# A change to a kernel

A Trainium2 kernel in raw Bass. Each change is traced through the code before it is run; then its result is given, and at the end why.

## The inputs

The reference program's inputs, by name, type and shape:

~~~text
x: float32 [3125, 128]
src: int32 [53125]
dst: int32 [53125]
L0_gnn_Mw: float32 [3, 128, 256]
L0_gnn_Mb: float32 [3, 128]
L0_gnn_Uw: float32 [3, 128, 1664]
L0_gnn_Ub: float32 [3, 128]
L0_gnn_bn_g: float32 [3, 128]
L0_gnn_bn_b: float32 [3, 128]
L0_gnn_mix_w: float32 [3, 128, 128]
L0_gnn_mix_b: float32 [3, 128]
L0_gnn_ln_g: float32 [3, 128]
L0_gnn_ln_b: float32 [3, 128]
~~~

## The kernel

This version passes the check below. Parts that the changes do not touch are left out, as marked.

~~~python
import math
import concourse.bass as bass
from concourse import mybir
from contextlib import ExitStack
FP32 = mybir.dt.float32
BF16 = mybir.dt.bfloat16
I32 = mybir.dt.int32
ALU = mybir.AluOpType
ACT = mybir.ActivationFunctionType
AX = mybir.AxisListType
P = 128
class Signal:
    def __init__(self, sem, per_layer, before=0):
        self.sem, self.per_layer, self.before = sem, per_layer, before
    def at(self, layer, k):
        return layer * self.per_layer + (self.before + k)
class Chain:
    def __init__(self, eng, sem):
        self.eng, self.sem, self.n = eng, sem, 0
    def step(self, ins):
        ins.then_inc(self.sem, 1)
        self.n += 1
    def wait(self):
        self.eng.wait_ge(self.sem, self.n)
    def restart(self):
        if self.n:
            self.wait()
            self.eng.sem_clear(self.sem)
            self.n = 0
def slot_plan(n_nodes, n_edges, n_tiles):
    mean = (n_edges - n_nodes) / n_nodes
    tail, law, beyond = 1.0, math.exp(-mean), []
    for k in range(4 * int(mean) + 64):
        tail -= law
        beyond.append(n_nodes * max(tail, 0.0))
        law *= mean / (k + 1)
    plan = []
    for t in range(n_tiles):
        most = 0.05 if t == 0 else P * t
        plan.append(next(k for k, b in enumerate(beyond) if b <= most))
    return [max(k, 8) for k in plan[::-1]], beyond
def ranks_over(beyond, n_nodes, k):
    if k >= len(beyond):
        return 0
    return math.ceil(beyond[k] + 2 * math.sqrt(beyond[k] * (1 - beyond[k] / n_nodes)))
def build(nc, x, src, dst, w_p, b_p, w_q, w_h, w_u, w_mix, v_cols, out):
    N, D = x.shape
    L = w_mix.shape[0]
    E = src.shape[0]
    T = -(-N // P)
    NP = T * P
    LAST = N - (T - 1) * P
    PADS = NP - N
    EP, EC = 125, E // 125
    HC = 25
    HCH = EC // HC
    assert EC == HC * HCH and HCH == 17
    PLAN, BEYOND = slot_plan(N, E, T)
    KW = PLAN[T - 1]
    LENT = PLAN[0]
    PLAN[T - 1] = KW - LENT
    assert PADS and PLAN[T - 1] > 0
    FEW = P - 16
    SHARED = {}
# ... lines 65 to 68 left out
    OWN_K = PLAN[T - 1]
# ... lines 70 to 91 left out
    NOV = -(-filled // P)
    OWN = {}
# ... lines 94 to 100 left out
    NL = T - 1 + len(SHARED[T - 1])
    STRIDE = HCH
    LEAD = STRIDE - 1
    WL = KW + LEAD
    NW = -(-(E // STRIDE + 1) // 16) * 16
    SHIFTS = [(16, KW), (8, KW + 7), (4, KW + 3), (2, KW + 1), (1, KW)]
    RW = D + KW + 4
    NODE, DEG, ARCS, START = (KW + i for i in range(4))
    BATCHES = [(0, 3), (3, 7), (7, 12), (12, 18), (18, T)]
    SP_LEN = STRIDE * (NW - 1) + WL
    BINS = -(-(KW + 4) // 4) * 4
    BB = BINS // 2
    assert BB * T <= 512
    GW = 4
    GROUPS, own_slots, shared_slots = [], [], []
    TOP_SHARED = len(SHARED[T - 1])
    EARLY = {6 + 2 * i: (lo, min(lo + GW, TOP_SHARED)) for i, lo in enumerate(range(0, TOP_SHARED, GW))}
    PLAN_T = PLAN[:T - 1] + [OWN_K]
    AT = range(T - 11, T - 3)
    WIDE = range(T - 7, T - 3)
    assert all(PLAN_T[t] - 1 >= (18 if t in WIDE else 16) for t in AT)
    AHEAD_OF = (0, 1, 3, 2)
# ... lines 123 to 148 left out
    NG = len(GROUPS)
    R = 14
    W = 2 * D + 1
# ... lines 152 to 158 left out
    AHEAD = [n for n, g in enumerate(GROUPS) if g[1] == -2]
    END = {tile_groups[t][-1]: t for t in range(T)}
    CLOSE = {tile_groups[t][-1]: t for t in range(T - 1)}
    FAR = T - 4
    SIZES = [3, 3] + [4] * ((T - 6) // 4) + [(T - 6) % 4] * ((T - 6) % 4 > 0)
    NC = len(SIZES)
    CH = [(T - sum(SIZES[:c + 1]), SIZES[c]) for c in range(NC)]
    SPANS = [(t, t + 4) for t in range(0, T - 5, 4)] + [(T - 5, T - 2), (T - 2, T - 1), (T - 1, T)]
    SPAN_OF = {hi - 1: (i, lo) for i, (lo, hi) in enumerate(SPANS)}
    chunk_of = {t: c for c, (t0, nt) in enumerate(CH) for t in range(t0, t0 + nt)}
    tiles_done = [sum(nt for _, nt in CH[:c]) for c in range(NC)]
    INV_N = 1.0 / N
    BN_EPS, LN_EPS, STD_EPS, SLOPE, DELTA = 1e-5, 1e-5, 1e-30, 0.01, 4.0
    ctx = ExitStack()
    with ctx:
        def sb(name, shape, dt=FP32):
            return ctx.enter_context(nc.sbuf_tensor(name, shape, dt))
        def sem(name):
            return ctx.enter_context(nc.semaphore(name))
        src_pad = nc.dram_tensor("src_pad", [SP_LEN], I32).ap()
        windows = nc.dram_tensor("windows", [NW, WL], I32).ap()
        rank_dram = nc.dram_tensor("rows_by_rank", [NP, RW], FP32).ap()
        p0_table = nc.dram_tensor("p_by_node", [NP, W], FP32).ap()
        p_table = nc.dram_tensor("p_by_rank", [NP, 2 * D], FP32).ap()
        wide = sb("wide_ident", [P, LAST + P])
        ident, shift = wide[:, LAST:], wide[:, 0:P]
# ... lines 185 to 218 left out
        amp = sb("amp", [P, T])
        att = sb("att", [P, T])
        x_r = sb("x_r", [P, T, D])
        hT = sb("hT", [P, NP])
# ... lines 223 to 226 left out
        G = sb("G", [P, R, GW, W])
        G_flat = G[:, :, :, :].rearrange("p r k f -> p (r k f)")
        def carver(flat, size):
            taken = [0]
            def carve(n):
                at = taken[0]
                taken[0] += n
                assert taken[0] <= size
                return flat[:, at:at + n]
            return carve
# ... lines 237 to 268 left out
        w_u_sb = sb("w_u_sb", [P, 4, 3 * D])
        w_sum = sb("w_sum", [P, 3 * D])
        w_own = sb("w_own", [P, 3 * D])
# ... lines 272 to 298 left out
        aggT = sb("aggT", [P, 2, 4 * D])
        u_sb = sb("u_sb", [P, 2, D])
# ... lines 301 to 305 left out
        ps = ctx.enter_context(nc.psum_tensor("ps", [P, 8, 512], FP32))
# ... lines 307 to 318 left out
        def transfers(n):
            t = GROUPS[n][0]
            return 16 * sum(len(OWN[t, s]) + sum(p[:2] == (t, s) for p in PARTS) for s in shared_slots[n])
# ... lines 322 to 384 left out
        s_need = sem("chunks_needed")
        begun = Signal(sem("tiles_begun"), T - 1)
        summed = Signal(sem("tiles_summed"), T)
        lent_sums = Signal(sem("lent_sums_copied"), 1)
        lent_extremes = Signal(sem("lent_extremes_copied"), 1)
        lent_moved = Signal(sem("lent_rows_moved"), 1)
        mean_sq = Signal(sem("squared_means"), T)
        low_ready = Signal(sem("extremes_ready"), T)
        var_ready = Signal(sem("variance_ready"), T)
        std_ready = Signal(sem("deviation_ready"), T)
        agg_turned = Signal(sem("aggregates_turned"), T)
        agg_copied = Signal(sem("aggregates_copied"), T)
        z_done = Signal(sem("update_products"), T)
        z_copied = Signal(sem("update_first_part"), T)
        u_ready = Signal(sem("update_ready"), T)
        u_turned = Signal(sem("update_turned"), T)
        u_copied = Signal(sem("update_copied"), T)
        bn_scaled = Signal(sem("mix_weights_scaled"), 1)
        bn_ready = Signal(sem("bn_folded"), 1)
        bn_var = Signal(sem("bn_variance"), 1)
        s_bnlog = sem("bn_log")
        bn_sd = Signal(sem("bn_inverse_deviation"), 1)
        bias_ps = Signal(sem("mix_bias_product"), 1)
        bias_ready = Signal(sem("mix_bias_ready"), 1)
        mixed = Signal(sem("mixed"), NC)
# ... lines 410 to 433 left out
        def rows_out(c):
            return 16 * sum(CH[i][1] for i in range(c % 2, c + 1, 2))
        block = ctx.enter_context(nc.Block())
        def hot(t):
            return slice(t * P, (t + 1) * P)
        def cols(c):
            t0, nt = CH[c]
            return slice(t0 * P, (t0 + nt) * P)
        def mix_bank(l, c):
            return c % 2 * (6 if l < L - 1 else 4)
        def over_bins(ap):
            return ap.rearrange("p (q f) -> p q f", q=2)
        @block.sync
        def _(sp):
# ... lines 448 to 481 left out
            def of_layer(w, l):
                return w[l]
            def update_weights(l):
                sp.dma_start(w_u_sb[:, :, :], of_layer(w_u, l)).then_inc(s_wu, 16)
                sp.dma_start(w_q_sb[:, :], of_layer(w_q, l)).then_inc(s_wu, 16)
                sp.dma_start(w_h_sb[:, :], of_layer(w_h, l)).then_inc(s_wu, 16)
            def mix_weights(l):
                sp.dma_start(w_mix_sb[:, :], of_layer(w_mix, l)).then_inc(s_wa, 16)
                sp.dma_start(v_sb[:, :], of_layer(v_cols, l)).then_inc(s_wa, 16)
# ... lines 491 to 500 left out
            def shared_rows(l):
                sp.wait_ge(shared_in.sem, shared_in.at(l, 16 * NOV))
                if l == 0:
                    sp.wait_ge(s_firstp, 16 * NC)
                else:
                    sp.wait_ge(p_stored.sem, p_stored.at(l - 1, 16 * NC))
                for n, (t, _, _, _) in enumerate(GROUPS):
                    if not shared_slots[n]:
                        continue
                    if n >= R:
                        sp.wait_ge(dve_used.sem, dve_used.at(l, n - R + 1))
                        if l == 0:
                            sp.wait_ge(rank_kept.sem, rank_kept.at(l, kept_to[n - R]))
                    for i, s in enumerate(shared_slots[n]):
                        at = own_slots[n] + i
                        for lo, hi in OWN[t, s]:
                            sp.dma_start(G[lo:hi, n % R, at, 0:2 * D], p_table[t * P + lo:t * P + hi, :])\
                                .then_inc(brought[n].sem, 16)
                        for _, _, lo, hi, _, c, o in (p for p in PARTS if p[:2] == (t, s)):
                            sp.dma_start(G[lo:hi, n % R, at, 0:2 * D], shared[o:o + hi - lo, c, 0:2 * D])\
                                .then_inc(brought[n].sem, 16)
            for l in range(L - 1):
                sp.wait_ge(p_added.sem, p_added.at(l, 0))
                sp.dma_start(w_p_sb[:, :], w_p[l + 1]).then_inc(s_wc, 16)
                sp.dma_start(b_p_sb[:, :], b_p[l + 1:l + 2, :].to_broadcast([P, D])).then_inc(s_wc, 16)
                shared_rows(l)
                sp.wait_ge(z_done.sem, z_done.at(l, T))
                update_weights(l + 1)
                for c, (t0, nt) in enumerate(CH):
                    sp.wait_ge(p_copied.sem, p_copied.at(l, c + 1))
                    if 2 <= c <= NC - 2:
                        sp.wait_ge(p_stored.sem, p_stored.at(l, 16 * c))
                    sp.dma_start(p_table[t0 * P:(t0 + nt) * P, :].rearrange("(t p) f -> p t f", p=P),
                                 base[:, t0:t0 + nt, TOP:SQR + 1, :].rearrange("p t a d -> p t (a d)"))\
                        .then_inc(p_stored.sem, 16)
                sp.wait_ge(negpart.sem, negpart.at(l, NC))
                mix_weights(l + 1)
            shared_rows(L - 1)
            for c in (NC - 2, NC - 1):
                sp.wait_ge(f_out[c % 2], rows_out(c))
        @block.gpsimd
        def _(pool):
# ... lines 543 to 545 left out
            g.iota(digit_row[:, :, :], [[1, P], [0, 1]], base=0, channel_multiplier=0,
                   allow_small_or_imprecise_dtypes=True).then_inc(s_digrow, 1)
            pool.wait_ge(s_digrow, 1)
            pool.sem_inc(s_const, 1)
# ... lines 550 to 592 left out
            for b, (t0, t1) in enumerate(BATCHES):
                for t in range(t0, t1):
                    g.indirect_dma_start(win_i[:, t, :], None, windows,
                                         bass.IndirectOffsetOnAxis(ap=row_i[:, t:t + 1], axis=0),
                                         bounds_check=NW - 1, oob_is_err=False).then_inc(s_wing[b], 16)
            pool.wait_ge(s_info, 1)
            pool.wait_ge(s_xn, 32)
# ... lines 600 to 680 left out
        def _(pe):
            mm = nc.tensor.matmul
            cnt = ps[:, 0, 0:T]
            def count(b, first, last, cnt=cnt):
                for c in range(HC):
                    ins = mm(cnt, hot_lo[:, b, :, c], hot_hi[:, b, :, c],
                             start=first and c == 0, stop=last and c == HC - 1)
                return ins
# ... lines 689 to 713 left out
            for q in range(2):
                mm(ps[:, 2 + q, 0:BB * T], before_b[:, :], hb[:, q, :], start=True, stop=True)
                ins = mm(ps[:, 4 + q, 0:BB * T], ones_b[:, :], hb[:, q, :], start=True, stop=True)
            ins.then_inc(s_places, 1)
            pe.wait_ge(s_info, 1)
            pe.wait_ge(s_xn, 32)
            pe.wait_ge(s_wc, 32)
            for s in range(NC + 1):
                if s < NC:
# ... lines 723 to 725 left out
                    for i in range(nt):
                        ins = nc.tensor.transpose(ps[:, s % 2, i * D:(i + 1) * D], rows[:, t0 + i, 0:D], ident[:, :])
                    ins.then_inc(s_nT, 1)
                c = s - 1
                if c >= 0:
# ... lines 731 to 737 left out
                    for i in range(nt):
                        ins = mm(ps[:, 2 + c % 2, i * D:(i + 1) * D], uT[:, hot(t0 + i)], w_p_sb[:, :],
                                 start=False, stop=i == nt - 1)
                    ins.then_inc(s_np, 1)
            pe.wait_ge(s_idx, 1)
            nc.tensor.transpose(ps[0:T, 4, 0:P], small[:, 3, :], ident[:, :]).then_inc(s_gT, 1)
            pe.wait_ge(s_most, 1)
            nc.tensor.transpose(ps[0:1, 5, 0:T], extra_t[:, :], ident[0:T, 0:T]).then_inc(s_mostT, 1)
            def project(l, c):
                t0, nt = CH[c]
                if c == 0:
                    pe.wait_ge(s_wc, 32 * (l + 2))
                pe.wait_ge(h_ready.sem, h_ready.at(l, c + 1))
                if c >= 2:
                    pe.wait_ge(p_added.sem, p_added.at(l, c - 1))
                for i in range(nt):
                    ins = mm(ps[:, 4 + c % 2, i * D:(i + 1) * D], hT[:, hot(t0 + i)], w_p_sb[:, :],
                             start=True, stop=True)
                ins.then_inc(p_ps.sem, 1)
            pe.wait_ge(s_xr, 16)
            pe.wait_ge(s_extra, 1)
            for s in range(NC + 1):
                if s < NC:
# ... lines 761 to 763 left out
                    for i in range(nt):
                        ins = nc.tensor.transpose(ps[:, s % 2, i * D:(i + 1) * D], x_r[:, t0 + i, :], ident[:, :])
                    ins.then_inc(s_xT, 1)
                if s >= 1:
                    project(-1, s - 1)
            def own_weights(l):
                pe.wait_ge(w_summed.sem, w_summed.at(l, 1))
                mm(ps[:, 5, 0:3 * D], w_q_sb[:, :], w_sum[:, :], start=True, stop=True).then_inc(w_turned.sem, 1)
            def weight_sums(l):
                pe.wait_ge(s_wc, 32 * (l + 2))
                pe.wait_ge(w_ready.sem, w_ready.at(l, 1))
                mm(ps[:, 5, 0:D], ones_d[:, :], w_p_sb[:, :], start=True, stop=True).then_inc(p_shift.sem, 1)
            def lend(l):
                if l < L - 1:
                    pe.wait_ge(p_low.sem, p_low.at(l, 1))
                pe.wait_ge(lent_sums.sem, lent_sums.at(l, 1))
                mm(ps[:, 5, 0:2 * D], shift[0:PADS, :], base[0:PADS, 0, S1:S2 + 1, :].rearrange("p a d -> p (a d)"),
                   start=True, stop=True)
                pe.wait_ge(lent_extremes.sem, lent_extremes.at(l, 1))
                for i, own in ((2, TOP), (3, LOW)):
                    mm(ps[:, 5, i * D:(i + 1) * D], shift[0:PADS, :], base[0:PADS, 0, own, :],
                       start=True, stop=False)
                    ins = mm(ps[:, 5, i * D:(i + 1) * D], ident[0:LAST, :], base[0:LAST, T - 1, own, :],
                             start=False, stop=True)
                ins.then_inc(lent_moved.sem, 1)
            def idle_products(count):
                for _ in range(count):
                    mm(ps[:, 6, :], ident[:, :], hT[:, 0:4 * D], start=True, stop=True)
            def centre_input(l, c):
                if c >= 2:
                    pe.wait_ge(normed.sem, normed.at(l, c - 1))
                mm(ps[:, 3 - c % 2, 0:CH[c][1] * D], centre[:, :], hT[:, cols(c)], start=True, stop=False)
            def give_input(c):
                t0, nt = CH[c]
                if c >= 2:
                    pe.wait_ge(f_done, tiles_done[c - 1])
                mm(ps[:, 6 + c % 2, 0:nt * D], ident[:, :], x_r[:, t0:t0 + nt, :].rearrange("p t d -> p (t d)"),
                   start=True, stop=False)
            def update_last(l):
                t, z = T - 1, ps[:, 4, 0:3 * D]
                parts = (ps[:, 1, 0:2 * D], ps[:, 0, 0:2 * D])
                pe.wait_ge(base_ready.sem, base_ready.at(l, NC))
                pe.wait_ge(u_ready.sem, u_ready.at(l, t))
                mm(z, hT[:, hot(t)], w_own[:, :], start=True, stop=False)
                pe.wait_ge(dve_used.sem, dve_used.at(l, tile_groups[t][-6] + 1))
                for c in range(2):
                    centre_input(l, c)
                idle_products(1)
                pe.wait_ge(dve_used.sem, dve_used.at(l, tile_groups[t][-5] + 1))
                idle_products(2)
                pe.wait_ge(dve_used.sem, dve_used.at(l, tile_groups[t][-4] + 1))
                idle_products(1)
                pe.wait_ge(dve_used.sem, dve_used.at(l, tile_groups[t][-3] + 1))
                idle_products(1)
                pe.wait_ge(dve_used.sem, dve_used.at(l, tile_groups[t][-2] + 1))
                idle_products(1)
                pe.wait_ge(agg_copied.sem, agg_copied.at(l, t))
                pe.wait_ge(low_ready.sem, low_ready.at(l, t + 1))
                for i in range(2):
                    ins = nc.tensor.transpose(parts[0][:, i * D:(i + 1) * D],
                                              agg[:, t % 2, i * D:(i + 1) * D], ident[:, :])
                ins.then_inc(half_turned.sem, 1)
                mm(ps[:, 6, 0:2 * D], ident[:, :], hT[:, 0:2 * D], start=True, stop=True)
                pe.wait_ge(std_ready.sem, std_ready.at(l, t + 1))
                for i in range(2):
                    ins = nc.tensor.transpose(parts[1][:, i * D:(i + 1) * D],
                                              agg[:, t % 2, (2 + i) * D:(3 + i) * D], ident[:, :])
                ins.then_inc(agg_turned.sem, 1)
                pe.wait_ge(half_copied.sem, half_copied.at(l, 1))
                for i in range(4):
                    if i == 2:
                        pe.wait_ge(agg_copied.sem, agg_copied.at(l, t + 1))
                    ins = mm(z, aggT[:, t % 2, i * D:(i + 1) * D], w_u_sb[:, i, :], start=False, stop=i == 3)
                ins.then_inc(z_done.sem, 1)
            def turn(l, t):
                pe.wait_ge(std_ready.sem, std_ready.at(l, t + 1))
                pe.wait_ge(low_ready.sem, low_ready.at(l, t + 1))
                if t >= 1:
                    pe.wait_ge(agg_copied.sem, agg_copied.at(l, t))
                for i in range(4):
                    ins = nc.tensor.transpose(ps[:, 2, i * D:(i + 1) * D],
                                              agg[:, t % 2, i * D:(i + 1) * D], ident[:, :])
                ins.then_inc(agg_turned.sem, 1)
            def update(l, t):
                z = ps[:, 4, 0:3 * D]
                if t == 0:
                    pe.wait_ge(w_ready.sem, w_ready.at(l, 1))
                if t == 0 or chunk_of[t] < chunk_of[t - 1]:
                    pe.wait_ge(base_ready.sem, base_ready.at(l, NC - chunk_of[t]))
                if t >= 1:
                    pe.wait_ge(u_ready.sem, u_ready.at(l, t))
                mm(z, hT[:, hot(t)], w_own[:, :], start=True, stop=False)
                pe.wait_ge(agg_copied.sem, agg_copied.at(l, t + 1))
                for i in range(4):
                    ins = mm(z, aggT[:, t % 2, i * D:(i + 1) * D], w_u_sb[:, i, :], start=False, stop=i == 3)
                ins.then_inc(z_done.sem, 1)
            def turn_update(l, t):
                pe.wait_ge(u_ready.sem, u_ready.at(l, t + 1))
                if t >= 1:
                    pe.wait_ge(u_copied.sem, u_copied.at(l, t))
                nc.tensor.transpose(ps[:, 7, 0:D], u_sb[:, t % 2, :], ident[:, :]).then_inc(u_turned.sem, 1)
            def rank_bounds():
                pe.wait_ge(s_sorted, 1)
                pe.wait_ge(agg_copied.sem, agg_copied.at(0, AT[-1] + 1))
                nc.tensor.transpose(ps[0:4, 2, 0:P], least_of[:, :], ident[:, :]).then_inc(s_leastT, 1)
                pe.wait_ge(s_least, 1)
                nc.tensor.transpose(ps[0:1, 2, P:P + 4], least_t[:, :], ident[0:4, 0:4]).then_inc(s_leastR, 1)
                pe.wait_ge(s_need, 1)
            def stage_a(l):
                own_weights(l)
                for t in range(T):
# ... lines 875 to 882 left out
                        if t >= 2:
                            turn_update(l, t - 2)
                        if t == FAR:
                            turn_update(l, t - 1)
                            update(l, t)
                            turn_update(l, t)
                    elif t < T - 1:
                        turn(l, t)
                        update(l, t)
                        turn_update(l, t)
                    else:
                        update_last(l)
                        turn_update(l, t)
                        idle_products(2 if l < L - 1 else 1)
                        if l == L - 1:
                            give_input(0)
                    if t == 1:
                        lend(l)
            def mix(l, c):
                w = CH[c][1] * D
                if c >= 2:
                    pe.wait_ge(biased.sem, biased.at(l, c - 1))
                mm(ps[:, mix_bank(l, c), 0:w], w_mix_bn[:, :], uT[:, cols(c)], start=True, stop=True).then_inc(mixed.sem, 1)
            def variances(l, c):
                w = CH[c][1] * D
                pe.wait_ge(csq.sem, csq.at(l, c + 1))
                if c >= 1:
                    pe.wait_ge(ln_log.sem, ln_log.at(l, c))
                mm(ps[:, 1, 0:w], ones_d[:, :], cb[:, 1, c % 2, 0:w], start=True, stop=True).then_inc(var_ps.sem, 1)
            def centre_rows(l, c):
                y = ps[:, 3 - c % 2, 0:CH[c][1] * D]
                pe.wait_ge(leaked.sem, leaked.at(l, c + 1))
                mm(y, centre[:, :], cb[:, 0, c % 2, 0:CH[c][1] * D], start=False, stop=True).then_inc(centred.sem, 1)
            def turn_rows(l, c):
                t0, nt = CH[c]
                y = ps[:, 6 + c % 2, 0:nt * D]
                pe.wait_ge(h_ready.sem, h_ready.at(l, c + 1))
                for i in range(nt):
                    ins = mm(y[:, i * D:(i + 1) * D], hT[:, hot(t0 + i)], ident[:, :], start=False, stop=i == nt - 1)
                ins.then_inc(f_turned, 1)
            def fold_bias(l):
                pe.wait_ge(bn_ready.sem, bn_ready.at(l, 1))
                mm(ps[:, 7, 0:1], w_mix_sb[:, :], mv[:, 6:7], start=True, stop=True).then_inc(bias_ps.sem, 1)
            def stage_b(l, next_layer):
                pe.wait_ge(bn_scaled.sem, bn_scaled.at(l, 1))
# ... lines 928 to 1008 left out
        def _(act):
# ... lines 1010 to 1012 left out
            for s in range(NC + 1):
                if s < NC:
                    act.wait_ge(s_nT, s + 1)
                    f(uT[:, cols(s)], ps[:, s % 2, 0:CH[s][1] * D], ACT.Copy).then_inc(s_nh, 1)
                c = s - 1
                if c >= 0:
# ... lines 1019 to 1023 left out
            def project(l, c):
                t0, nt = CH[c]
                act.wait_ge(p_added.sem, p_added.at(l, c + 1))
                f(base[:, t0:t0 + nt, SQR, :], base[:, t0:t0 + nt, TOP, :], ACT.Square).then_inc(p_copied.sem, 1)
            for s in range(NC + 2):
                if s < NC:
                    act.wait_ge(s_xT, s + 1)
                    f(hT[:, cols(s)], ps[:, s % 2, 0:CH[s][1] * D], ACT.Copy).then_inc(h_ready.sem, 1)
                if s >= 2:
                    project(-1, s - 2)
            act.wait_ge(s_rows, 1)
            act.wait_ge(s_const, 3)
            f(amp[:, :], deg_r[:, :], ACT.Ln, bias=two_c[:, 0:1]).then_inc(s_lnd, 1)
            def bases(l):
                act.wait_ge(p_copied.sem, p_copied.at(l, 0))
                for c, (t0, nt) in reversed(list(enumerate(CH))):
                    if l:
                        f(hT[:, cols(c)], hT[:, cols(c)], ACT.Identity, bias=neg_one[:, 0:1])
                    f(base[:, t0:t0 + nt, LOW, :], base[:, t0:t0 + nt, TOP, :], ACT.Copy)
                    for t in range(t0, t0 + nt):
                        ins = f(base[:, t, S1:S2 + 1, :], base[:, t, TOP:SQR + 1, :], ACT.Copy,
                                scale=self_w[:, t:t + 1])
                    ins.then_inc(base_ready.sem, 1)
            def keep_ranks(l, n):
                t, _, k0, _ = GROUPS[n]
                nk = own_slots[n]
                if n == tile_groups[2][0]:
                    act.wait_ge(shared_in.sem, shared_in.at(l, 16 * NOV))
                    f(shared_index[:, :, 0], shared[:, :, 2 * D], ACT.Copy).then_inc(s_skept, 1)
                if nk == 0:
                    return
                act.wait_ge(gathered[n % R].sem, gathered[n % R].at(l, slot_before[n]))
                kept = index[:, t:t + nk, k0] if n in AHEAD else index[:, t, k0:k0 + nk]
                f(kept, G[:, n % R, 0:nk, 2 * D], ACT.Copy).then_inc(rank_kept.sem, 1)
            def begin(l, t):
                n = tile_groups[t][0]
                act.wait_ge(gathered[n % R].sem, gathered[n % R].at(l, slot_before[n]))
                if n in brought:
                    act.wait_ge(brought[n].sem, brought[n].at(l, transfers(n)))
                if t:
                    act.wait_ge(low_ready.sem, low_ready.at(l, t))
                f(run, G[:, n % R, :, 0:2 * D], ACT.Copy)
                f(top, G[:, n % R, :, 0:D], ACT.Copy)
                f(low, G[:, n % R, :, 0:D], ACT.Copy).then_inc(begun.sem, 1)
            def square_mean(l, t):
                act.wait_ge(summed.sem, summed.at(l, t + 1))
                if t >= 2:
                    act.wait_ge(var_ready.sem, var_ready.at(l, t - 1))
                f(msq[:, t % 2, :], tot[:, t % 2, 0:D], ACT.Square, scale=rdeg[:, t:t + 1]).then_inc(mean_sq.sem, 1)
                if t == 0:
                    f(base[0:PADS, 0, S1:S2 + 1, :], tot[0:PADS, 0, :].rearrange("p (a d) -> p a d", d=D),
                      ACT.Copy).then_inc(lent_sums.sem, 1)
            def deviation(l, t):
                act.wait_ge(var_ready.sem, var_ready.at(l, t + 1))
                f(agg[:, t % 2, 2 * D:3 * D], agg[:, t % 2, 3 * D:4 * D], ACT.Sqrt,
                  bias=eps_std[:, 0:1]).then_inc(std_ready.sem, 1)
            def copy_turned(l, t):
                if t >= 2:
                    act.wait_ge(z_done.sem, z_done.at(l, t - 1))
                if t == T - 1:
                    act.wait_ge(half_turned.sem, half_turned.at(l, 1))
                    f(aggT[:, t % 2, 0:2 * D], ps[:, 1, 0:2 * D], ACT.Copy).then_inc(half_copied.sem, 1)
                    act.wait_ge(agg_turned.sem, agg_turned.at(l, t + 1))
                    f(aggT[:, t % 2, 2 * D:4 * D], ps[:, 0, 0:2 * D], ACT.Copy).then_inc(agg_copied.sem, 1)
                    return
                act.wait_ge(agg_turned.sem, agg_turned.at(l, t + 1))
                f(aggT[:, t % 2, :], ps[:, 2, :], ACT.Copy).then_inc(agg_copied.sem, 1)
            def copy_product(l, t):
                act.wait_ge(z_done.sem, z_done.at(l, t + 1))
                if t >= 2:
                    act.wait_ge(u_turned.sem, u_turned.at(l, t - 1))
                f(u_sb[:, t % 2, :], ps[:, 4, 0:D], ACT.Copy).then_inc(z_copied.sem, 1)
            def copy_update(l, t):
                if t == 0:
                    act.wait_ge(s_wa, 32 * (l + 1))
                act.wait_ge(u_turned.sem, u_turned.at(l, t + 1))
                f(uT[:, hot(t)], ps[:, 7, 0:D], ACT.Identity, bias=v_sb[:, 5:6]).then_inc(u_copied.sem, 1)
            def stage_a(l):
                bases(l)
                for n in range(NG + 3):
                    if l == 0 and n < NG:
                        keep_ranks(l, n)
                    if n < NG and GROUPS[n][1] == 0 and GROUPS[n][0] < T - 1:
                        begin(l, GROUPS[n][0])
# ... lines 1108 to 1135 left out
            def add_bias(l, c):
                w = CH[c][1] * D
                act.wait_ge(mixed.sem, mixed.at(l, c + 1))
                if c >= 2:
                    act.wait_ge(centred.sem, centred.at(l, c - 1))
                f(cb[:, 0, c % 2, 0:w], ps[:, mix_bank(l, c), 0:w], ACT.Identity, bias=mix_bias[:, 0:1]).then_inc(biased.sem, 1)
            def square_centred(l, c):
                w = CH[c][1] * D
                act.wait_ge(centred.sem, centred.at(l, c + 1))
                if c >= 2:
                    act.wait_ge(normed.sem, normed.at(l, c - 1))
                f(cb[:, 1, c % 2, 0:w], ps[:, 3 - c % 2, 0:w], ACT.Square).then_inc(csq.sem, 1)
            def log_variance(l, c):
                w = CH[c][1] * D
                act.wait_ge(var_ps.sem, var_ps.at(l, c + 1))
                f(cb[:, 1, c % 2, 0:w], ps[:, 1, 0:w], ACT.Ln, bias=eps_ln[:, 0:1]).then_inc(ln_log.sem, 1)
            def inverse_root(l, c):
                w = CH[c][1] * D
                act.wait_ge(ln_log.sem, ln_log.at(l, c + 1))
                f(cb[:, 1, c % 2, 0:w], cb[:, 1, c % 2, 0:w], ACT.Exp, scale=-0.5).then_inc(ln_sd.sem, 1)
            def exponential(l, c):
                w = CH[c][1] * D
                act.wait_ge(negpart.sem, negpart.at(l, c + 1))
                f(cb[:, 2, c % 2, 0:w], cb[:, 2, c % 2, 0:w], ACT.Exp).then_inc(expd.sem, 1)
            def final_deviation(c):
                nt = CH[c][1]
                act.wait_ge(f_var, c + 1)
                f(fsd[:, 0, c % 2, 0:nt], fmv[:, c % 2, 0:nt, 1], ACT.Ln, bias=eps_ln[:, 0:1]).then_inc(f_log, 1)
                act.wait_ge(f_log, c + 1)
                f(fsd[:, 0, c % 2, 0:nt], fsd[:, 0, c % 2, 0:nt], ACT.Exp, scale=-0.5).then_inc(f_sd, 1)
            def final_norm(c):
                act.wait_ge(f_shift, c + 1)
                if c >= 2:
                    act.wait_ge(f_out[c % 2], rows_out(c - 2))
                for i in range(CH[c][1]):
                    f(o_sb[:, c % 2, i * D:(i + 1) * D], ps[:, 6 + c % 2, i * D:(i + 1) * D], ACT.Identity,
                      scale=fsd[:, 0, c % 2, i:i + 1], bias=fsd[:, 1, c % 2, i:i + 1]).then_inc(f_done, 1)
            def stage_b(l, next_layer):
                act.wait_ge(bn_var.sem, bn_var.at(l, 1))
# ... lines 1175 to 1275 left out
        def _(dve):
            v = nc.vector
            ch = Chain(dve, s_dch)
            TT, TS, STT = v.tensor_tensor, v.tensor_scalar, v.scalar_tensor_tensor
# ... lines 1280 to 1283 left out
            def split(s0, s1):
                ch.step(TS(digits_of[:, 0, s0:s1, :], arcs[:, s0:s1, :], P - 1, None, ALU.bitwise_and))
                ch.step(TS(digits_of[:, 1, s0:s1, :], arcs[:, s0:s1, :], 7, None, ALU.logical_shift_right))
                ch.wait()
                for b in range(2):
                    ch.step(v.tensor_copy(digits_to[:, b, s0:s1, :], digits_of[:, b, s0:s1, :]))
                ch.wait()
            def hots(b, at):
                lo = digit_b[:, 0:1, bass.ds(at, HC)]
                hi = digit_b[:, 1:2, bass.ds(at, HC)]
                TT(hot_lo[:, b, :, :], digits[0:EP, :, :], lo.to_broadcast([EP, P, HC]), ALU.is_equal)
                TT(hot_hi[:, b, :, :], digits[0:EP, 0:T, :], hi.to_broadcast([EP, T, HC]),
                   ALU.is_equal).then_inc(s_digits, 1)
# ... lines 1297 to 1351 left out
            def win(i, t0, t1, w, o=0):
                return win_f[:, i, :].rearrange("p (t k) -> p t k", k=WL)[:, t0:t1, o:o + w]
            def per_node(ap, t0, t1, w):
                return ap[:, t0:t1].rearrange("p (t a) -> p t a", a=1).to_broadcast([P, t1 - t0, w])
            def shift_windows(b):
                t0, t1 = BATCHES[b]
                dve.wait_ge(s_wing[b], 16 * (t1 - t0))
                ch.step(v.tensor_copy(win(0, t0, t1, WL), win_i[:, t0:t1, :]))
                for i, (by, w) in enumerate(SHIFTS):
                    ch.wait()
                    ch.step(v.copy_predicated(win(0, t0, t1, w), per_node(bits_i[:, i, :], t0, t1, w),
                                              win(0, t0, t1, w, by)))
                ch.wait()
# ... lines 1365 to 1453 left out
            def project(l, c):
                t0, nt = CH[c]
                if c == 0:
                    dve.wait_ge(s_wc, 32 * (l + 2))
                dve.wait_ge(p_ps.sem, p_ps.at(l, c + 1))
                TT(base[:, t0:t0 + nt, TOP, :], ps[:, 4 + c % 2, 0:nt * D].rearrange("p (t d) -> p t d", d=D),
                   (b_p_low if l >= 0 else b_p_sb)[:, :].rearrange("p (t d) -> p t d", t=1).to_broadcast([P, nt, D]),
                   ALU.add).then_inc(p_added.sem, 1)
# ... lines 1462 to 1506 left out
            def order_slots():
                dve.wait_ge(rank_kept.sem, rank_kept.at(0, kept_to[tile_groups[AT[-1]][-1]]))
                A, B = sort_a, sort_b
# ... lines 1510 to 1514 left out
                def apart(x, y, above, below):
                    ch.step(TT(above, x, y, ALU.max))
                    ch.step(TT(below, x, y, ALU.min))
                    ch.wait()
# ... lines 1519 to 1542 left out
            def least_ranks():
                dve.wait_ge(s_leastT, 1)
                v.tensor_reduce(least_t[:, :], ps[0:4, 2, 0:P], AX.X, ALU.min).then_inc(s_least, 1)
# ... lines 1546 to 1604 left out
            def own_rows(l, n):
                t = GROUPS[n][0]
                if t == 0 or chunk_of[t] < chunk_of[t - 1]:
                    dve.wait_ge(base_ready.sem, base_ready.at(l, NC - chunk_of[t]))
                dve.wait_ge(dve_used.sem, dve_used.at(l, n + 1))
                ch.step(TT(run[:, 0, :], run[:, 0, :], base[:, t, S1:S2 + 1, :].rearrange("p a d -> p (a d)"), ALU.add))
                if t:
                    ch.step(TT(top[:, 0, :], top[:, 0, :], base[:, t, TOP, :], ALU.max))
                    ch.step(TT(low[:, 0, :], low[:, 0, :], base[:, t, LOW, :], ALU.min))
                ch.wait()
            def borrow(l):
                dve.wait_ge(base_ready.sem, base_ready.at(l, NC))
                dve.wait_ge(lent_moved.sem, lent_moved.at(l, 1))
                if l == 0:
                    dve.wait_ge(s_firstp, 16 * NC)
                rows = base[:, T - 1, S1:S2 + 1, :].rearrange("p a d -> p (a d)")
                ch.step(TT(rows, rows, ps[:, 5, 0:2 * D], ALU.add))
                for i, own, op in ((2, TOP, ALU.max), (3, LOW, ALU.min)):
                    rows = base[:, T - 1, own, :]
                    ch.step(TT(rows, rows, ps[:, 5, i * D:(i + 1) * D], op))
                ch.wait()
            def own_weights(l):
                dve.wait_ge(s_wu, 48 * (l + 1))
                TT(w_sum[:, :], w_u_sb[:, 0, :], w_u_sb[:, 1, :], ALU.add).then_inc(w_summed.sem, 1)
                dve.wait_ge(w_turned.sem, w_turned.at(l, 1))
                v.tensor_copy(w_own[:, D:3 * D], ps[:, 5, D:3 * D])
                TT(w_own[:, 0:D], ps[:, 5, 0:D], w_h_sb[:, :], ALU.add).then_inc(w_ready.sem, 1)
# ... lines 1632 to 1634 left out
                def of_tile(ap, t):
                    return ap[:, bass.ds(t, 1)]
                def of_base(i, k, t):
                    return base[:, bass.ds(t, 1), i:i + k, :].rearrange("p a k d -> p (a k d)")
# ... lines 1639 to 1683 left out
            def close(l, n):
# ... lines 1685 to 1690 left out
                sums = v.tensor_reduce(tot[:, t % 2, :], run.rearrange("p k f -> p f k"), AX.X, ALU.add)
                sums.then_inc(summed.sem, 1) if whole else ch.step(sums)
                most = v.tensor_reduce(agg[:, t % 2, 0:D], top.rearrange("p k d -> p d k"), AX.X, ALU.max)
                ch.step(most)
                least = v.tensor_reduce(agg[:, t % 2, D:2 * D], low.rearrange("p k d -> p d k"), AX.X, ALU.min)
                least.then_inc(low_ready.sem, 1) if ends else ch.step(least)
                if not ends:
                    ch.wait()
                if t == 0:
                    lend(l)
            def lend(l):
                most, least = agg[:, 0, 0:D], agg[:, 0, D:2 * D]
                v.tensor_copy(base[0:PADS, 0, TOP, :], most[0:PADS, :])
                v.tensor_copy(base[0:PADS, 0, LOW, :], least[0:PADS, :]).then_inc(lent_extremes.sem, 1)
                dve.wait_ge(lent_extremes.sem, lent_extremes.at(l, 1))
                TT(most, most, base[:, 0, TOP, :], ALU.max)
                TT(least, least, base[:, 0, LOW, :], ALU.min).then_inc(low_ready.sem, 1)
            def variance(l, t):
                dve.wait_ge(mean_sq.sem, mean_sq.at(l, t + 1))
                ch.step(STT(var[:, t % 2, :], tot[:, t % 2, D:2 * D], rdeg[:, t:t + 1], msq[:, t % 2, :],
                            ALU.mult, ALU.subtract))
                ch.wait()
                TS(agg[:, t % 2, 3 * D:4 * D], var[:, t % 2, :], 0.0, None, ALU.max).then_inc(var_ready.sem, 1)
            def combine(l, t):
                U, z = u_sb[:, t % 2, :], ps[:, 4, :]
                dve.wait_ge(z_copied.sem, z_copied.at(l, t + 1))
                ch.step(STT(U, z[:, D:2 * D], amp[:, t:t + 1], U, ALU.mult, ALU.add))
                ch.wait()
                STT(U, z[:, 2 * D:3 * D], att[:, t:t + 1], U, ALU.mult, ALU.add).then_inc(u_ready.sem, 1)
            def statistics(l, t):
                if t not in SPAN_OF:
                    return
                i, lo = SPAN_OF[t]
                dve.wait_ge(u_copied.sem, u_copied.at(l, t + 1))
                ch.step(v.bn_stats(bstats[:, i, :], uT[:, max(lo * P, PADS):(t + 1) * P]))
            def stage_a(l):
                own_weights(l)
                if l:
# ... lines 1729 to 1732 left out
                for n in range(NG + 3):
                    if n == 2 and l < L - 1:
                        dve.wait_ge(p_shift.sem, p_shift.at(l, 1))
                        STT(b_p_low[:, :], ps[:, 5, 0:D], -float(D), b_p_sb[:, :],
                            ALU.mult, ALU.add).then_inc(p_low.sem, 1)
                    if n < NG:
                        accumulate(l, n)
# ... lines 1740 to 1782 left out
            def leak(l, c):
                t_c = cb[:, 0, c % 2, 0:CH[c][1] * D]
                dve.wait_ge(biased.sem, biased.at(l, c + 1))
                STT(t_c, t_c, SLOPE, t_c, ALU.mult, ALU.max).then_inc(leaked.sem, 1)
            def norm(l, c):
                w = CH[c][1] * D
                dve.wait_ge(ln_sd.sem, ln_sd.at(l, c + 1))
                STT(hT[:, cols(c)], ps[:, 3 - c % 2, 0:w], v_sb[:, 3:4], cb[:, 1, c % 2, 0:w],
                    ALU.mult, ALU.mult).then_inc(normed.sem, 1)
            def negative_part(l, c):
                w = CH[c][1] * D
                dve.wait_ge(normed.sem, normed.at(l, c + 1))
                TS(cb[:, 2, c % 2, 0:w], hT[:, cols(c)], v_sb[:, 4:5], 0.0, ALU.add, ALU.min)\
                    .then_inc(negpart.sem, 1)
            def elu_plus_one(l, c):
                w = CH[c][1] * D
                dve.wait_ge(expd.sem, expd.at(l, c + 1))
                STT(hT[:, cols(c)], hT[:, cols(c)], beta_up[:, 0:1], cb[:, 2, c % 2, 0:w], ALU.add, ALU.max)\
                    .then_inc(h_ready.sem, 1)
            def final_statistics(c):
                nt = CH[c][1]
                dve.wait_ge(f_turned, c + 1)
                for i in range(nt):
                    ch.step(v.bn_stats(fstats[:, i, :], ps[:, 6 + c % 2, i * D:(i + 1) * D]))
                ch.wait()
                for i in range(nt):
                    ch.step(v.bn_aggr(fmv[:, c % 2, i, :], fstats[:, i, :]))
                ch.wait()
                dve.sem_inc(f_var, 1)
            def final_shift(c):
                nt = CH[c][1]
                dve.wait_ge(f_sd, c + 1)
                STT(fsd[:, 1, c % 2, 0:nt], fmv[:, c % 2, 0:nt, 0], -1.0, fsd[:, 0, c % 2, 0:nt],
                    ALU.mult, ALU.mult).then_inc(f_shift, 1)
# ... lines 1817 to 1900 left out
def kernel(x, src, dst, L0_gnn_Mw, L0_gnn_Mb, L0_gnn_Uw, L0_gnn_Ub, L0_gnn_bn_g, L0_gnn_bn_b,
# ... lines 1902 to 1906 left out
    L, D = Mw.shape[0], Mw.shape[1]
# ... lines 1908 to 1916 left out
    args = [nc.dram_tensor(f"in_{k}", a.shape, mybir.dt.from_np(a.dtype), kind="ExternalInput").ap()
            for k, a in arrays.items()]
    out = nc.dram_tensor("out_h", arrays["x"].shape, FP32, kind="ExternalOutput").ap()
# ... lines 1920 to 1923 left out
~~~

## The check

Each version is built for the chip and then run in the instruction-level simulator with its race detector on. The run must end, and the outputs must be finite and agree with the reference within bounds. A version can fail by a data race, a semaphore race, a deadlock, NaN or inf, wrong values, a read of memory that it has not written, or a refusal by the build. The simulator fills memory that was never written with NaN and refuses most reads of bytes that still belong to an earlier tile.

## Change 1, to the kernel above

~~~diff
--- before.py
+++ after.py
@@ -394,6 +394,7 @@
         std_ready = Signal(sem("deviation_ready"), T)
         agg_turned = Signal(sem("aggregates_turned"), T)
         agg_copied = Signal(sem("aggregates_copied"), T)
+        near_done = Signal(sem("update_products_for_amp"), 1)
         z_done = Signal(sem("update_products"), T)
         z_copied = Signal(sem("update_first_part"), T)
         u_ready = Signal(sem("update_ready"), T)
@@ -524,7 +525,7 @@
                 sp.dma_start(w_p_sb[:, :], w_p[l + 1]).then_inc(s_wc, 16)
                 sp.dma_start(b_p_sb[:, :], b_p[l + 1:l + 2, :].to_broadcast([P, D])).then_inc(s_wc, 16)
                 shared_rows(l)
-                sp.wait_ge(z_done.sem, z_done.at(l, T))
+                sp.wait_ge(u_turned.sem, u_turned.at(l, T))
                 update_weights(l + 1)
                 for c, (t0, nt) in enumerate(CH):
                     sp.wait_ge(p_copied.sem, p_copied.at(l, c + 1))
@@ -788,7 +789,7 @@
                 ins.then_inc(lent_moved.sem, 1)
             def idle_products(count):
                 for _ in range(count):
-                    mm(ps[:, 6, :], ident[:, :], hT[:, 0:4 * D], start=True, stop=True)
+                    mm(ps[:, 1, :], ident[:, :], hT[:, 0:4 * D], start=True, stop=True)
             def centre_input(l, c):
                 if c >= 2:
                     pe.wait_ge(normed.sem, normed.at(l, c - 1))
@@ -800,11 +801,12 @@
                 mm(ps[:, 6 + c % 2, 0:nt * D], ident[:, :], x_r[:, t0:t0 + nt, :].rearrange("p t d -> p (t d)"),
                    start=True, stop=False)
             def update_last(l):
-                t, z = T - 1, ps[:, 4, 0:3 * D]
+                t, near, far, plain = T - 1, ps[:, 4, 0:D], ps[:, 6, 0:D], ps[:, 7, 0:D]
                 parts = (ps[:, 1, 0:2 * D], ps[:, 0, 0:2 * D])
                 pe.wait_ge(base_ready.sem, base_ready.at(l, NC))
                 pe.wait_ge(u_ready.sem, u_ready.at(l, t))
-                mm(z, hT[:, hot(t)], w_own[:, :], start=True, stop=False)
+                mm(near, hT[:, hot(t)], w_own[:, D:2 * D], start=True, stop=False)
+                mm(far, hT[:, hot(t)], w_own[:, 2 * D:3 * D], start=True, stop=False)
                 pe.wait_ge(dve_used.sem, dve_used.at(l, tile_groups[t][-6] + 1))
                 for c in range(2):
                     centre_input(l, c)
@@ -823,7 +825,8 @@
                     ins = nc.tensor.transpose(parts[0][:, i * D:(i + 1) * D],
                                               agg[:, t % 2, i * D:(i + 1) * D], ident[:, :])
                 ins.then_inc(half_turned.sem, 1)
-                mm(ps[:, 6, 0:2 * D], ident[:, :], hT[:, 0:2 * D], start=True, stop=True)
+                pe.wait_ge(u_copied.sem, u_copied.at(l, t))
+                mm(plain, w_own[:, 0:D], hT[:, hot(t)], start=True, stop=False)
                 pe.wait_ge(std_ready.sem, std_ready.at(l, t + 1))
                 for i in range(2):
                     ins = nc.tensor.transpose(parts[1][:, i * D:(i + 1) * D],
@@ -833,8 +836,18 @@
                 for i in range(4):
                     if i == 2:
                         pe.wait_ge(agg_copied.sem, agg_copied.at(l, t + 1))
-                    ins = mm(z, aggT[:, t % 2, i * D:(i + 1) * D], w_u_sb[:, i, :], start=False, stop=i == 3)
+                    turned = aggT[:, t % 2, i * D:(i + 1) * D]
+                    ins = mm(near, turned, w_u_sb[:, i, D:2 * D], start=False, stop=i == 3)
+                    if i == 3:
+                        ins.then_inc(near_done.sem, 1)
+                    ins = mm(far, turned, w_u_sb[:, i, 2 * D:3 * D], start=False, stop=i == 3)
                 ins.then_inc(z_done.sem, 1)
+                for i in range(4):
+                    mm(plain, w_u_sb[:, i, 0:D], aggT[:, t % 2, i * D:(i + 1) * D], start=False, stop=False)
+                pe.wait_ge(z_copied.sem, z_copied.at(l, t + 1))
+                mm(plain, u_sb[:, t % 2, :], ident[:, :], start=False, stop=False)
+                pe.wait_ge(u_ready.sem, u_ready.at(l, t + 1))
+                mm(plain, u_sb[:, 1 - t % 2, :], ident[:, :], start=False, stop=True).then_inc(u_turned.sem, 1)
             def turn(l, t):
                 pe.wait_ge(std_ready.sem, std_ready.at(l, t + 1))
                 pe.wait_ge(low_ready.sem, low_ready.at(l, t + 1))
@@ -892,7 +905,6 @@
                         turn_update(l, t)
                     else:
                         update_last(l)
-                        turn_update(l, t)
                         idle_products(2 if l < L - 1 else 1)
                         if l == L - 1:
                             give_input(0)
@@ -1089,9 +1101,15 @@
                 act.wait_ge(agg_turned.sem, agg_turned.at(l, t + 1))
                 f(aggT[:, t % 2, :], ps[:, 2, :], ACT.Copy).then_inc(agg_copied.sem, 1)
             def copy_product(l, t):
-                act.wait_ge(z_done.sem, z_done.at(l, t + 1))
+                if t == T - 1:
+                    act.wait_ge(near_done.sem, near_done.at(l, 1))
+                else:
+                    act.wait_ge(z_done.sem, z_done.at(l, t + 1))
                 if t >= 2:
                     act.wait_ge(u_turned.sem, u_turned.at(l, t - 1))
+                if t == T - 1:
+                    f(u_sb[:, t % 2, :], ps[:, 4, 0:D], ACT.Copy, scale=amp[:, t:t + 1]).then_inc(z_copied.sem, 1)
+                    return
                 f(u_sb[:, t % 2, :], ps[:, 4, 0:D], ACT.Copy).then_inc(z_copied.sem, 1)
             def copy_update(l, t):
                 if t == 0:
@@ -1713,6 +1731,12 @@
                 TS(agg[:, t % 2, 3 * D:4 * D], var[:, t % 2, :], 0.0, None, ALU.max).then_inc(var_ready.sem, 1)
             def combine(l, t):
                 U, z = u_sb[:, t % 2, :], ps[:, 4, :]
+                if t == T - 1:
+                    dve.wait_ge(z_done.sem, z_done.at(l, t + 1))
+                    dve.wait_ge(u_turned.sem, u_turned.at(l, t))
+                    TS(u_sb[:, 1 - t % 2, :], ps[:, 6, 0:D], att[:, t:t + 1], None,
+                       ALU.mult).then_inc(u_ready.sem, 1)
+                    return
                 dve.wait_ge(z_copied.sem, z_copied.at(l, t + 1))
                 ch.step(STT(U, z[:, D:2 * D], amp[:, t:t + 1], U, ALU.mult, ALU.add))
                 ch.wait()
~~~

### Trace

1. Hunks in order.
- Adds `near_done`, 1 per layer.
- SP: the wait before `update_weights(l + 1)` moves from `z_done` T to `u_turned` T.
- `idle_products` writes bank 1 instead of bank 6.
- `update_last`: `z` splits into `near` (bank 4), `far` (bank 6), `plain` (bank 7), each `0:D`; `near` and `far` are started.
- The filler matmul on bank 6 becomes a wait `u_copied` ≥ t and the start of `plain`.
- `near`, `far`, `plain` accumulate; `near_done`, `z_done`, `u_turned` are incremented; both slots of `u_sb` are read.
- `turn_update(l, T-1)` is removed.
- ACT `copy_product(T-1)`: waits `near_done`, copies bank 4 scaled by `amp`.
- DVE `combine(T-1)`: writes `u_sb[:, 1 - t % 2]` from bank 6 times `att`.

2. Values, with t = T-1 and D = 128 (bank-wide `4 * D` = 512). Old: U = z[0:D] + amp·z[D:2D] + att·z[2D:3D], then transposed into bank 7. New: `mm(plain, w_own[:, 0:D], hT[:, hot(t)])` gives w_ownᵀ·hT, shape [feature, node], the transpose of the old first part. The four `w_u_sb[:, i, 0:D]` matmuls against `aggT` add the rest of it. `mm(plain, u_sb[...], ident)` gives u_sbᵀ, so amp·near and att·far arrive transposed. `amp` and `att` scale per partition, and partitions of `near`/`far` are nodes. The sum equals Uᵀ.

3. Written-bits. The Trainium skill, "PSUM — Partial Sum Buffer", states that a starting matmul clears the bits of its whole bank. Does any start or transpose fall inside an open group? Between the starts and stops: `centre_input` uses banks 3 and 2, `idle_products` bank 1, `parts` banks 1 and 0. The filler on bank 6 is gone. Banks 4, 6, 7 each hold one group, so the accumulations stay intact.

4. Counts per layer. `z_done`: still T. `z_copied`, `u_ready`: one increment in the new branches, still T. `u_turned`: T-1 from `turn_update` plus one on the last `plain` matmul, T. Totals match the `Signal` constants. The removed `turn_update(T-1)` carried `u_ready` ≥ T and `u_copied` ≥ T-1; both reappear inside `update_last`.

5. Cycle? PE waits `u_copied` ≥ T-1 before the second transposes, needing `copy_update(T-2)` on ACT. Could ACT place that behind a wait on `agg_turned` T? ACT `stage_a` is partly left out. On PE, `turn_update(l, T-2)` is printed ahead of `update_last` (`elif t < T - 1` branch), and `copy_update(T-2)` needs only that. PE then waits `z_copied` T (needs `near_done`, already issued, and `u_turned` ≥ T-2) and `u_ready` T (needs `z_done` T and `u_turned` ≥ T-1, both issued earlier). No cycle appears in the printed lines.

6. Bank 4. The start follows `u_ready` ≥ T-1, so `combine(T-2)` and `copy_product(T-2)` have read it. ACT reads after `near_done`, carried by the last `near` matmul; PE continues on banks 6 and 7 only. DVE no longer reads bank 4 for this tile. Closed by `near_done`.

7. Bank 6. DVE reads after `z_done` T, carried by the last `far` matmul. Next writers: `give_input(0)` and `mix` with `mix_bank` 6, both after `pe.wait_ge(u_ready.sem, u_ready.at(l, t + 1))`, which the DVE read increments. One earlier reader of bank 6, `add_bias`, belongs to the previous layer, and the old idle writes stood at nearly the same place behind `dve_used` waits; `base_ready` and `u_ready` of this layer come from ACT and DVE work issued after it.

8. Bank 7 and `u_sb`. The start of `plain` follows `u_copied` ≥ T-1, the last ACT read. `copy_update(T-1)` waits `u_turned` T. Slot `1 - t % 2` was read by the transpose of T-2, closed by DVE's `u_turned` ≥ T-1; its writers `combine(T-2)` and `copy_product(T-2)` precede that transpose through `u_ready`. Slot `t % 2`: ACT waits `u_turned` ≥ T-2. In the next layer, `copy_product(0)` and `(1)` write both slots after `z_done` of that layer, incremented by matmuls that complete after the last `plain` matmuls: "TensorE: Matmul & The Clock Gate" states that matmuls start and end in program order.

9. SP. `w_u_sb` is now read after `z_done` T by the four `plain` matmuls. The new wait `u_turned` T sits on a later matmul, which covers them and `w_own`-side reads.

10. `aggT[:, t % 2]` is now read after `z_done` T. Next writer: `copy_turned` of layer l+1 for tile 0 or 1, waiting `agg_turned` of that layer, a later PE instruction. Ordered.

11. Bank 1, idle writes before the transposes. Within `update_last` all idles precede the `parts[0]` transposes on the same engine; a transpose overwrites columns 0:2D. `log_variance` of layer l-1 and the prologue copies read bank 1 earlier; PE has since waited on `h_ready`/`base_ready` increments that ACT issued behind them. No conflict with these reads arises there.

12. Bank 1, idle writes after `update_last`. Does `idle_products(2 ...)` hit ACT's read `ps[:, 1, 0:2 * D]`? That read increments `half_copied`, and PE has waited `half_copied.at(l, 1)`. Closed. The next use in the printed lines is `variances` (start, later on PE), with ACT reading after `var_ps`. Bank 6 could not keep the idles inside `update_last`, since the `far` group is open there; bank 1 is free.

13. Other callers of `idle_products`? PE `stage_b` (lines 928 to 1008) is left out. A call there between `variances` and `log_variance` would clobber bank 1. In the unchanged code an idle on bank 6 in `stage_b` would meet `mix_bank` 6 for odd chunks, or the open `give_input(0)` group in the last layer, which makes such calls possible only at the very start of the stage, before any `variances`. The printed lines show no such call.

14. Concurrent PSUM access at the tail: ACT on bank 4, DVE on bank 6, PE on bank 7. Three distinct banks. During `far` i = 3, PE writes bank 6 while ACT reads bank 4; distinct as well.

15. Operands. ACT Copy with a `[P, 1]` pointer scale reads PSUM and writes fp32 SBUF; "ScalarE: Activation LUTs" states that scale may be a per-partition pointer. `amp` is finished for ACT? It is written by ACT's Ln and possibly refined on DVE in lines left out; DVE's `combine(T-2)` uses `amp`, increments `u_ready`, PE waits it, then `near_done` reaches ACT, so any writer is ordered. `TS` has one PSUM input and a pointer scalar. One more semaphore comes out of the 256 on the core, of which some are reserved.

16. `hT` and `w_own` are read slightly later by the `plain` start; their next writers follow `centred` and next-layer `w_turned`, both later PE increments.

17. Weighing. No fault shows in the printed lines. The riskiest new access is DVE's write to `u_sb[:, 1 - t % 2, :]`, closed by `dve.wait_ge(u_turned.sem, u_turned.at(l, t))`, followed by the idle write to bank 1, closed by the `half_copied` wait. The remaining risk lies in the unprinted ACT order against the earlier `u_copied` wait and in unprinted idle calls. The forecast is a pass.

Verdict before the run: it passes the check (chance of passing: 82 in 100).

### Result

The version passed the check. It also gave the right result on a Trainium2 chip.

## Why change 1 passed

A near version failed with a data race:

~~~text
PsumBankConflict: PSUM bank conflict (core 0): DVE READ(ps) and the earlier Activation READ(ps) both use PSUM bank 4, partitions 0-31, and nothing orders them: the earlier instruction is Activation instruction #376 and engine DVE is only synchronized with Activation instructions through #375.
Prior Instruction I-7845 : ACT Activation wait:S[update_turned]>=23 out=[dt.float32@u_sb_set:[[256, 128], [1, 128]]] in=[dt.float32@ps_set+2176:[[4096, 128], [1, 128]], 0, dt.float32@amp_set+24:[[25, 128], [1, 1]], 0] func=ActivationFunctionType.Copy  update:S[update_first_part]++1
[cut]
~~~

From that version to this one (the hunks that bear on the fault; 2 others are left out):

~~~diff
--- before.py
+++ after.py
@@ -395,4 +395,5 @@
         agg_turned = Signal(sem("aggregates_turned"), T)
         agg_copied = Signal(sem("aggregates_copied"), T)
+        near_done = Signal(sem("update_products_for_amp"), 1)
         z_done = Signal(sem("update_products"), T)
         z_copied = Signal(sem("update_first_part"), T)
@@ -789,5 +790,5 @@
             def idle_products(count):
                 for _ in range(count):
-                    mm(ps[:, 6, :], ident[:, :], hT[:, 0:4 * D], start=True, stop=True)
+                    mm(ps[:, 1, :], ident[:, :], hT[:, 0:4 * D], start=True, stop=True)
             def centre_input(l, c):
                 if c >= 2:
@@ -801,9 +802,10 @@
                    start=True, stop=False)
             def update_last(l):
-                t, z, plain = T - 1, ps[:, 4, D:3 * D], ps[:, 7, 0:D]
+                t, near, far, plain = T - 1, ps[:, 4, 0:D], ps[:, 6, 0:D], ps[:, 7, 0:D]
                 parts = (ps[:, 1, 0:2 * D], ps[:, 0, 0:2 * D])
                 pe.wait_ge(base_ready.sem, base_ready.at(l, NC))
                 pe.wait_ge(u_ready.sem, u_ready.at(l, t))
-                mm(z, hT[:, hot(t)], w_own[:, D:3 * D], start=True, stop=False)
+                mm(near, hT[:, hot(t)], w_own[:, D:2 * D], start=True, stop=False)
+                mm(far, hT[:, hot(t)], w_own[:, 2 * D:3 * D], start=True, stop=False)
                 pe.wait_ge(dve_used.sem, dve_used.at(l, tile_groups[t][-6] + 1))
                 for c in range(2):
@@ -835,5 +837,9 @@
                     if i == 2:
                         pe.wait_ge(agg_copied.sem, agg_copied.at(l, t + 1))
-                    ins = mm(z, aggT[:, t % 2, i * D:(i + 1) * D], w_u_sb[:, i, D:3 * D], start=False, stop=i == 3)
+                    turned = aggT[:, t % 2, i * D:(i + 1) * D]
+                    ins = mm(near, turned, w_u_sb[:, i, D:2 * D], start=False, stop=i == 3)
+                    if i == 3:
+                        ins.then_inc(near_done.sem, 1)
+                    ins = mm(far, turned, w_u_sb[:, i, 2 * D:3 * D], start=False, stop=i == 3)
                 ins.then_inc(z_done.sem, 1)
                 for i in range(4):
@@ -1096,9 +1102,12 @@
                 f(aggT[:, t % 2, :], ps[:, 2, :], ACT.Copy).then_inc(agg_copied.sem, 1)
             def copy_product(l, t):
-                act.wait_ge(z_done.sem, z_done.at(l, t + 1))
+                if t == T - 1:
+                    act.wait_ge(near_done.sem, near_done.at(l, 1))
+                else:
+                    act.wait_ge(z_done.sem, z_done.at(l, t + 1))
                 if t >= 2:
                     act.wait_ge(u_turned.sem, u_turned.at(l, t - 1))
                 if t == T - 1:
-                    f(u_sb[:, t % 2, :], ps[:, 4, D:2 * D], ACT.Copy, scale=amp[:, t:t + 1]).then_inc(z_copied.sem, 1)
+                    f(u_sb[:, t % 2, :], ps[:, 4, 0:D], ACT.Copy, scale=amp[:, t:t + 1]).then_inc(z_copied.sem, 1)
                     return
                 f(u_sb[:, t % 2, :], ps[:, 4, 0:D], ACT.Copy).then_inc(z_copied.sem, 1)
@@ -1726,5 +1735,5 @@
                     dve.wait_ge(z_done.sem, z_done.at(l, t + 1))
                     dve.wait_ge(u_turned.sem, u_turned.at(l, t))
-                    TS(u_sb[:, 1 - t % 2, :], z[:, 2 * D:3 * D], att[:, t:t + 1], None,
+                    TS(u_sb[:, 1 - t % 2, :], ps[:, 6, 0:D], att[:, t:t + 1], None,
                        ALU.mult).then_inc(u_ready.sem, 1)
                     return
~~~

The change lets ACT and DVE scale the last tile's two products in parallel: `combine` for `t == T - 1` returns before `dve.wait_ge(z_copied.sem, ...)`, which orders DVE's bank 4 reads behind ACT's copy for the other tiles. It holds because the products sit in separate banks: `near, far, plain = ... ps[:, 4, 0:D], ps[:, 6, 0:D], ps[:, 7, 0:D]`.

The rule, from the Trainium skill, "PSUM — Partial Sum Buffer": two engines on one bank and quadrant at once collide, read against read and on disjoint columns included. The message applies the same rule.

The near version kept both products in `ps[:, 4, D:3 * D]`. I-7845 is ACT's copy with scale `amp`: offset 2176 = 4·512 + 128 is `ps[:, 4, D:2 * D]`. The message is cut before the DVE instruction; the one printed DVE read of bank 4 for this tile is `TS` on `z[:, 2 * D:3 * D]`; it waited on PE semaphores only.

Further changes go with the split. `idle_products` moves to bank 1, so none of its starting matmuls overwrites the open `far` group (keeping bank 6: not run). ACT may read bank 4 early because `near_done` rides on the last `near` matmul. The chip run gave the right result.

The trace in hindsight. Step 14 decided it: ACT on bank 4, DVE on bank 6, PE on bank 7; steps 3, 6 and 7 support it. Step 17 ranked the `u_sb` write as riskiest, while the near version failed on the shared bank.

Step 13 uses a true premise, "would meet `mix_bank` 6 for odd chunks, or the open `give_input(0)` group" to place such calls "only at the very start"; that conclusion about left-out lines was a guess. Step 15, "It is written by ACT's Ln and possibly refined", guessed too. Steps 5, 7 and 11 rested on left-out `stage_a` and `stage_b` order. Step 11 also credits `h_ready` to ACT, which in the printed lines holds only for the prologue copies; in the layers DVE's `elu_plus_one` increments it. The pass settles those doubts: no deadlock, no clobber of bank 1.

To carry over. When a change drops the wait between ACT and DVE so that both read matmul results at once, check that the two reads lie in different PSUM banks or quadrants, since disjoint columns do not suffice. Then check that no filler matmul starts in a bank that now holds an open group.
